# Software-pipelined conv/attention/routing block: order of the GpSimd reciprocal-root steps, and the waits around TensorE's expert-weight product

A Trainium2 kernel in raw Bass, reviewed for correctness before it was run.

## The reference

~~~python
import numpy as np
import jax
import jax.numpy as jnp
def _softmax(x, axis=-1):
    return jax.nn.softmax(x, axis=axis)
def _gelu(x):
    return jax.nn.gelu(x, approximate=True)
def _silu(x):
    return jax.nn.silu(x)
def _sigmoid(x):
    return jax.nn.sigmoid(x)
def _layernorm(x, axis=-1, eps=1e-05):
    m = jnp.mean(x, axis=axis, keepdims=True)
    v = jnp.var(x, axis=axis, keepdims=True)
    return (x - m) / jnp.sqrt(v + eps)
def _scatter_add(tgt, idx, src, axis=0):
    return tgt.at[idx].add(src)
def _segment_sum(src, seg, n):
    return jax.ops.segment_sum(src, seg, n)
kernel_name = 'mk_conv_attn_hybrid_d2_conv_nchw512_r4_95f944'
def setup_inputs(seed: int=0):
    np.random.seed(seed)
    _w = jnp.asarray
    def _rec_inputs():
        import jax
        import jax.numpy as jnp
        _gk = jax.random.key(seed)
        x = -0.000125 + 0.9999 * jax.random.normal(jax.random.fold_in(_gk, 1), (16, 128, 16, 16), jnp.float32)
        return x
    x = _rec_inputs()
    def _L0_conv_setup():
        import jax, jax.numpy as jnp
        import numpy as np
        B, C, H, W, K = (16, 128, 16, 16, 7)
        LN_EPS = 1e-05
        key = jax.random.key(seed)
        ks = jax.random.split(key, 6)
        x = jax.random.normal(ks[0], (B, C, H, W), dtype=jnp.float32)
        K_w = jax.random.normal(ks[1], (K * K, C), dtype=jnp.float32) * 0.02
        K_b = jnp.zeros((K * K,), dtype=jnp.float32)
        conv0_w = jax.random.normal(ks[2], (C, C), dtype=jnp.float32) * 0.02
        conv0_b = jnp.zeros((C,), dtype=jnp.float32)
        ln_w = jnp.ones((C, K, K), dtype=jnp.float32)
        ln_b = jnp.zeros((C, K, K), dtype=jnp.float32)
        conv1_w = jax.random.normal(ks[3], (C, C), dtype=jnp.float32) * 0.02
        conv1_b = jnp.zeros((C,), dtype=jnp.float32)
        return {'x': x, 'K_w': K_w, 'K_b': K_b, 'conv0_w': conv0_w, 'conv0_b': conv0_b, 'ln_w': ln_w, 'ln_b': ln_b, 'conv1_w': conv1_w, 'conv1_b': conv1_b}
    _L0_conv_all = _L0_conv_setup()
    _L0_conv_in = {k: v for k, v in _L0_conv_all.items() if k in ('K_w', 'K_b', 'conv0_w', 'conv0_b', 'ln_w', 'ln_b', 'conv1_w', 'conv1_b')}
    del _L0_conv_all
    def _L1_attn_setup():
        import jax, jax.numpy as jnp
        import numpy as np
        key = jax.random.key(seed)
        x = jax.random.normal(key, (8, 512, 128), dtype=jnp.float32)
        return {'x': x}
    _L1_attn_all = _L1_attn_setup()
    _L1_attn_in = {k: v for k, v in _L1_attn_all.items() if k in ()}
    del _L1_attn_all
    def _L1_ffn_setup():
        import jax, jax.numpy as jnp
        import numpy as np
        B, S, D = (4, 512, 128)
        E, H, K = (8, 256, 2)
        def _moe_forward(x, router_w, router_b, w1, b1, wg, bg, wv, bv, w2, b2):
            b, s, d = x.shape
            xf = x.reshape(-1, d)
            T = xf.shape[0]
            scores = xf @ router_w + router_b
            probs = jax.nn.softmax(scores, axis=-1)
            topk_p, topk_i = jax.lax.top_k(probs, K)
            gates = jnp.zeros((T, E), xf.dtype).at[jnp.arange(T)[:, None], topk_i].set(topk_p)
            h = jnp.einsum('td,edh->teh', xf, w1) + b1[None]
            gated = jax.nn.silu(jnp.einsum('teh,ehf->tef', h, wg) + bg[None]) * (jnp.einsum('teh,ehf->tef', h, wv) + bv[None])
            y = jnp.einsum('tef,efd->ted', gated, w2) + b2[None]
            out = jnp.einsum('ted,te->td', y, gates)
            return out.reshape(b, s, d)
        key = jax.random.key(seed)
        ks = jax.random.split(key, 8)
        s_in = 0.02
        return {'x': jax.random.normal(ks[0], (B, S, D), jnp.float32), 'router_w': jax.random.normal(ks[1], (D, E), jnp.float32) * s_in, 'router_b': jnp.zeros((E,), jnp.float32), 'w1': jax.random.normal(ks[2], (E, D, H), jnp.float32) * s_in, 'b1': jnp.zeros((E, H), jnp.float32), 'wg': jax.random.normal(ks[3], (E, H, H), jnp.float32) * s_in, 'bg': jnp.zeros((E, H), jnp.float32), 'wv': jax.random.normal(ks[4], (E, H, H), jnp.float32) * s_in, 'bv': jnp.zeros((E, H), jnp.float32), 'w2': jax.random.normal(ks[5], (E, H, D), jnp.float32) * s_in, 'b2': jnp.zeros((E, D), jnp.float32)}
    _L1_ffn_all = _L1_ffn_setup()
    _L1_ffn_in = {k: v for k, v in _L1_ffn_all.items() if k in ('router_w', 'router_b', 'w1', 'b1', 'wg', 'bg', 'wv', 'bv', 'w2', 'b2')}
    del _L1_ffn_all
    return {'x': x, 'L0_conv_K_w': _L0_conv_in['K_w'], 'L0_conv_K_b': _L0_conv_in['K_b'], 'L0_conv_conv0_w': _L0_conv_in['conv0_w'], 'L0_conv_conv0_b': _L0_conv_in['conv0_b'], 'L0_conv_ln_w': _L0_conv_in['ln_w'], 'L0_conv_ln_b': _L0_conv_in['ln_b'], 'L0_conv_conv1_w': _L0_conv_in['conv1_w'], 'L0_conv_conv1_b': _L0_conv_in['conv1_b'], 'L1_ffn_router_w': _L1_ffn_in['router_w'], 'L1_ffn_router_b': _L1_ffn_in['router_b'], 'L1_ffn_w1': _L1_ffn_in['w1'], 'L1_ffn_b1': _L1_ffn_in['b1'], 'L1_ffn_wg': _L1_ffn_in['wg'], 'L1_ffn_bg': _L1_ffn_in['bg'], 'L1_ffn_wv': _L1_ffn_in['wv'], 'L1_ffn_bv': _L1_ffn_in['bv'], 'L1_ffn_w2': _L1_ffn_in['w2'], 'L1_ffn_b2': _L1_ffn_in['b2']}
def reference(x, L0_conv_K_w, L0_conv_K_b, L0_conv_conv0_w, L0_conv_conv0_b, L0_conv_ln_w, L0_conv_ln_b, L0_conv_conv1_w, L0_conv_conv1_b, L1_ffn_router_w, L1_ffn_router_b, L1_ffn_w1, L1_ffn_b1, L1_ffn_wg, L1_ffn_bg, L1_ffn_wv, L1_ffn_bv, L1_ffn_w2, L1_ffn_b2):
    import jax
    import jax.numpy as jnp
    def _L0_conv_ref(x, K_w, K_b, conv0_w, conv0_b, ln_w, ln_b, conv1_w, conv1_b):
        import jax, jax.numpy as jnp
        import numpy as np
        B, C, H, W, K = (16, 128, 16, 16, 7)
        LN_EPS = 1e-05
        b, c, h, w = x.shape
        kk = K_w.shape[0]
        k = int(round(kk ** 0.5))
        hw = h * w
        query = x.reshape(b, c, hw)
        key = jnp.einsum('bchw,oc->bohw', x, K_w) + K_b[None, :, None, None]
        key = key.reshape(b, kk, hw).transpose(0, 2, 1)
        key = jax.nn.softmax(key, axis=1)
        filters = jnp.einsum('bcn,bnk->bck', query, key).reshape(b, c, k, k)
        filters = jnp.einsum('bcij,oc->boij', filters, conv0_w) + conv0_b[None, :, None, None]
        mean = jnp.mean(filters, axis=(1, 2, 3), keepdims=True)
        var = jnp.var(filters, axis=(1, 2, 3), keepdims=True)
        filters = (filters - mean) * jax.lax.rsqrt(var + LN_EPS)
        filters = filters * ln_w[None] + ln_b[None]
        filters = jax.nn.relu(filters)
        filters = jnp.einsum('bcij,oc->boij', filters, conv1_w) + conv1_b[None, :, None, None]
        wgt = filters.reshape(b * c, 1, k, k)
        x_r = x.reshape(1, b * c, h, w)
        pad = k // 2
        out = jax.lax.conv_general_dilated(x_r, wgt, window_strides=(1, 1), padding=[(pad, pad), (pad, pad)], feature_group_count=b * c, dimension_numbers=('NCHW', 'OIHW', 'NCHW'))
        return out.reshape(b, c, h, w)
    def _L1_attn_ref(x):
        import jax, jax.numpy as jnp
        import numpy as np
        q = jnp.tanh(x)
        scale = 1.0 / jnp.sqrt(jnp.asarray(x.shape[-1], dtype=x.dtype))
        scores = jnp.einsum('bsd,btd->bst', q, q) * scale
        a = jax.nn.softmax(scores, axis=-1)
        return jnp.einsum('bst,btd->bsd', a, x)
    def _L1_ffn_ref(x, router_w, router_b, w1, b1, wg, bg, wv, bv, w2, b2):
        import jax, jax.numpy as jnp
        import numpy as np
        B, S, D = (4, 512, 128)
        E, H, K = (8, 256, 2)
        def _moe_forward(x, router_w, router_b, w1, b1, wg, bg, wv, bv, w2, b2):
            b, s, d = x.shape
            xf = x.reshape(-1, d)
            T = xf.shape[0]
            scores = xf @ router_w + router_b
            probs = jax.nn.softmax(scores, axis=-1)
            topk_p, topk_i = jax.lax.top_k(probs, K)
            gates = jnp.zeros((T, E), xf.dtype).at[jnp.arange(T)[:, None], topk_i].set(topk_p)
            h = jnp.einsum('td,edh->teh', xf, w1) + b1[None]
            gated = jax.nn.silu(jnp.einsum('teh,ehf->tef', h, wg) + bg[None]) * (jnp.einsum('teh,ehf->tef', h, wv) + bv[None])
            y = jnp.einsum('tef,efd->ted', gated, w2) + b2[None]
            out = jnp.einsum('ted,te->td', y, gates)
            return out.reshape(b, s, d)
        return _moe_forward(x, router_w, router_b, w1, b1, wg, bg, wv, bv, w2, b2)
    def _gn(v, G=32, eps=1e-05):
        B_, C_, H_, W_ = v.shape
        g = v.reshape(B_, G, C_ // G, H_, W_)
        m = jnp.mean(g, axis=(2, 3, 4), keepdims=True)
        s = jnp.var(g, axis=(2, 3, 4), keepdims=True)
        return ((g - m) / jnp.sqrt(s + eps)).reshape(v.shape)
    def _ln_c(v, eps=1e-06):
        m = jnp.mean(v, axis=1, keepdims=True)
        s = jnp.var(v, axis=1, keepdims=True)
        return (v - m) / jnp.sqrt(s + eps)
    def _ln_t(v, eps=1e-05):
        m = jnp.mean(v, axis=-1, keepdims=True)
        s = jnp.var(v, axis=-1, keepdims=True)
        return (v - m) / jnp.sqrt(s + eps)
    def _to_tokens(v):
        B_, C_, H_, W_ = v.shape
        return v.reshape(B_, C_, H_ * W_).transpose(0, 2, 1)
    def _from_tokens(t, like):
        B_, C_, H_, W_ = like.shape
        return t.transpose(0, 2, 1).reshape(B_, C_, H_, W_)
    x = x + _L0_conv_ref(_gn(x), L0_conv_K_w, L0_conv_K_b, L0_conv_conv0_w, L0_conv_conv0_b, L0_conv_ln_w, L0_conv_ln_b, L0_conv_conv1_w, L0_conv_conv1_b)
    t = _to_tokens(x)
    t = t + _L1_attn_ref(_ln_t(t))
    t = t + _L1_ffn_ref(_ln_t(t), L1_ffn_router_w, L1_ffn_router_b, L1_ffn_w1, L1_ffn_b1, L1_ffn_wg, L1_ffn_bg, L1_ffn_wv, L1_ffn_bv, L1_ffn_w2, L1_ffn_b2)
    x = _from_tokens(t, x)
    return x
_drawn_inputs = setup_inputs
def setup_inputs(seed=0):
    import zlib
    import numpy as np
    out = dict(_drawn_inputs(seed))
    spreads = {'L0_conv_K_b': (0.0, 2.0),
     'L0_conv_conv0_b': (0.0, 0.1),
     'L0_conv_ln_w': (1.0, 0.2),
     'L0_conv_ln_b': (0.0, 0.1),
     'L0_conv_conv1_b': (0.0, 0.1),
     'L1_ffn_router_b': (0.0, 0.8),
     'L1_ffn_b1': (0.0, 0.8),
     'L1_ffn_bg': (0.0, 0.8),
     'L1_ffn_bv': (0.0, 0.8),
     'L1_ffn_b2': (0.0, 2.0)}
    factors = {'L1_ffn_router_w': 5.451,
     'L1_ffn_w1': 8.0,
     'L1_ffn_wg': 8.0,
     'L1_ffn_wv': 8.0,
     'L1_ffn_w2': 8.0}
    for name, (base, spread) in spreads.items():
        noise = np.random.default_rng([zlib.crc32(name.encode()), seed]).standard_normal(out[name].shape)
        drawn = base * np.exp(spread * noise) if base else spread * noise
        out[name] = jnp.asarray(drawn.astype(out[name].dtype))
    for name, factor in factors.items():
        out[name] = (out[name] * factor).astype(out[name].dtype)
    return out
~~~

## The kernel before

This version failed with a data race:

~~~text
PsumBankConflict: PSUM bank conflict (core 0): PE WRITE(bank6) and the earlier Activation READ(bank6) both use PSUM bank 6, partitions 0-31, and nothing orders them: the earlier instruction is Activation instruction #6 and engine PE is only synchronized with Activation instructions through #0. Two engines may not access one 2048-byte PSUM bank within the same 32-partition quadrant at the same time, reads included and whether or not their bytes overlap (here partitions 0-127 on Activation and 0-127 on PE): the bank is one single-ported RAM per partition and the hardware does not arbitrate. On trn2 the NEFF runs to completion and NRT reports TRAINIUM_NC_ERROR_TYPE_PSUM_COLLISION (NRT_EXEC_COMPLETED_WITH_ERR, code 1004), a colliding read can return corrupted data and a colliding Activation or DVE write is mostly dropped; measured for every pairing of a PE write, an Activation read or write and a DVE read or write in one block, clean across quadrants and across banks. Order the two with a semaphore wait, or put them on different banks. (neuron-cc's scheduler fences such pairs, in a pass concourse does not run; Tile serializes the accesses to each PSUM bank.)
Prior Instruction I-389 : ACT Activation wait:S[wmul_psum]>=1 out=[dt.float32@w_all_set:[[4096, 128], [1, 512]]] in=[dt.float32@bank6_set:[[512, 128], [1, 512]], 0, 1, 0] func=ActivationFunctionType.Copy  update:S[wmul_done]++1
[cut]
~~~

Parts that the change does not touch are left out, as marked.

~~~python
from contextlib import ExitStack
import numpy as np
import concourse.bass as bass
from concourse import mybir
F32 = mybir.dt.float32
BF16 = mybir.dt.bfloat16
U32 = mybir.dt.uint32
I32 = mybir.dt.int32
ALU = mybir.AluOpType
ACT = mybir.ActivationFunctionType
AX = mybir.AxisListType
P = 128
BATCH, C, SIDE_IN, TAPS = 16, 128, 16, 7
HW = SIDE_IN * SIDE_IN
KK = TAPS * TAPS
KKP = 64
GROUP = C // 32
PAIRS = BATCH // 2
CHUNKS = HW // P
TILES = 2 * CHUNKS
PAIR_TOKENS = 2 * HW
TOKENS = BATCH * HW
EXPERTS, HID = 8, 256
EPS = 1e-5
PAD = TAPS // 2
SIDE = SIDE_IN + PAD
FREQS = (SIDE * SIDE + 1) // 2
HALF = (FREQS + 1) // 2
REGION = TOKENS + P
ROWS = EXPERTS * REGION + P
ROW = C + 4
UNROLL = 8
BLOCKS = -(-(2 * TOKENS // P + EXPERTS - 1) // UNROLL) * UNROLL
SKIP = 1 << 20
# ... lines 35 to 62 left out
WIDTHS = {"ident": P, "group": P, "mean": P, "before": P, "fwd": CHUNKS * 4 * HALF,
          "tapf": 4 * HALF, "inv": 4 * HW}
STARTS = dict(zip(WIDTHS, np.cumsum([0] + list(WIDTHS.values())).tolist()))
CONST_COLS = sum(WIDTHS.values())
# ... lines 67 to 71 left out
def build(nc, a, out):
    ctx = ExitStack()
    def sb(name, shape, dt=F32):
        return ctx.enter_context(nc.sbuf_tensor(name, shape, dt))
    def sem(name):
        return ctx.enter_context(nc.semaphore(name))
    with ctx:
        rows_dram = nc.dram_tensor("rows_dram", (ROWS, ROW), F32, kind="Internal").ap()
        moe_dram = nc.dram_tensor("moe_dram", (2 * TOKENS, C), F32, kind="Internal").ap()
# ... lines 81 to 109 left out
        gn_e2 = sb("gn_e2", [P, 2])
        gn_var = sb("gn_var", [P, 2])
        gn_rstd = sb("gn_rstd", [P, 2, 2])
        gbuf = sb("gbuf", [P, 2, PAIR_TOKENS])
        gt = sb("gt", [P, 2, CHUNKS, 2 * C])
# ... lines 115 to 153 left out
        z2t = sb("z2t", [P, PAIR_TOKENS])
        minus_half = sb("minus_half", [P, TILES])
        iota8 = sb("iota8", [P, EXPERTS])
        dest = sb("dest", [P, PAIRS, TILES, 2], U32)
# ... lines 158 to 171 left out
        banks = [ctx.enter_context(nc.psum_tensor(f"bank{i}", [P, 512], F32)) for i in range(8)]
# ... lines 173 to 183 left out
        gn_avg, gn_dev_done, gn_sq_done, gn_e2_done = sem("gn_avg"), sem("gn_dev_done"), sem("gn_sq_done"), sem("gn_e2_done")
        gn_avg2, gn_var_done, gn_rstd_done = sem("gn_avg2"), sem("gn_var_done"), sem("gn_rstd_done")
        g_done, keys_done, gt_psum, gt_done = sem("g_done"), sem("keys_done"), sem("gt_psum"), sem("gt_done")
        kmax_done, kshift1, kshift_done, kexp_done = sem("kmax_done"), sem("kshift1"), sem("kshift_done"), sem("kexp_done")
        krec_done, kprob_done, pt_psum, pt_done = sem("krec_done"), sem("kprob_done"), sem("pt_psum"), sem("pt_done")
        fraw_psum, fraw_done = sem("fraw_psum"), sem("fraw_done")
        ghat_psum, ghat_done = sem("ghat_psum"), sem("ghat_done")
        wmul_psum, wmul_done = sem("wmul_psum"), sem("wmul_done")
        wbias_psum, wbias_done = sem("wbias_psum"), sem("wbias_done")
        conv0_psum, f0_done, fsum_done = sem("conv0_psum"), sem("f0_done"), sem("fsum_done")
# ... lines 194 to 214 left out
        def stages(i):
            return [p if 0 <= p < PAIRS else None for p in (i, i - 1, i - 2, i - 3)]
        def products(dve, b, q):
            g = ghat[:, b % 2, 2 * q:2 * q + 2, :]
            w = bank_d[q][0:HALF, :].rearrange("p (r c) -> p r c", r=2)
            dve.wait_ge(ghat_done, 2 * b + q + 1)
            dve.wait_ge(what_psum, 2 * b + q + 1)
            if b >= 1:
                dve.wait_ge(conv_psum, b)
            dve.tensor_tensor(prod[:, q, 0:2, :], w, g, ALU.mult)
            dve.tensor_tensor(prod[:, q, 2, :], w[:, 0, :], g[:, 1, :], ALU.mult)
            dve.tensor_tensor(prod[:, q, 3, :], w[:, 1, :], g[:, 0, :], ALU.mult).then_inc(prod_done, 1)
            dve.wait_ge(prod_done, 2 * b + q + 1)
            dve.tensor_tensor(zhat[:, 2 * q, :], prod[:, q, 0, :], prod[:, q, 1, :], ALU.subtract)
            dve.tensor_tensor(zhat[:, 2 * q + 1, :], prod[:, q, 2, :], prod[:, q, 3, :], ALU.add).then_inc(zhat_done, 1)
        def route(dve, d):
            dve.wait_ge(logit_psum, d + 1)
            dve.tensor_tensor(logits[:, :, :], bank_b[:, 0:32].rearrange("p (t e) -> p t e", t=TILES),
                              spread(router_b[:, :], 1, TILES), ALU.add).then_inc(logits_done, 1)
            dve.wait_ge(logits_done, d + 1)
            for t in range(TILES):
                last = dve.max(sorted8[:, t, :], logits[:, t, :])
            last.then_inc(sorted_done, 1)
            dve.wait_ge(sorted_done, d + 1)
            for t in range(TILES):
                last = dve.max_index(index8[:, t, :], sorted8[:, t, :], logits[:, t, :])
            last.then_inc(index_done, 1)
            dve.tensor_tensor(lshift[:, :, :], sorted8[:, :, :], spread(sorted8[:, :, 0], 2, 8), ALU.subtract).then_inc(lshift_done, 1)
            dve.wait_ge(index_done, d + 1)
            for t in range(TILES):
                last = dve.tensor_tensor(chosen[:, t, :, :], spread(iota8[:, :], 1, 2),
                                         spread(index8[:, t, 0:2], 2, EXPERTS), ALU.is_equal)
            last.then_inc(chosen_done, 1)
            dve.wait_ge(chosen_done, d + 1)
            dve.tensor_tensor(either[:, :, :], chosen[:, :, 0, :], chosen[:, :, 1, :], ALU.add).then_inc(either_done, 1)
            dve.wait_ge(lexp_done, d + 1)
            dve.reduce_sum(lsum[:, :], lexp[:, :, :], AX.X).then_inc(lsum_done, 1)
            dve.wait_ge(lsum_done, d + 1)
            dve.reciprocal(lrec[:, :], lsum[:, :]).then_inc(lrec_done, 1)
            dve.wait_ge(lrec_done, d + 1)
            dve.tensor_tensor(row[:, d % 2, :, :, C], lexp[:, :, 0:2], spread(lrec[:, :], 2, 2), ALU.mult)
            dve.wait_ge(rank_psum, d + 1)
            if d == 0:
                dve.wait_ge(iota_ready, 2 + CHUNKS)
            else:
                dve.wait_ge(base_done, d)
            dve.tensor_tensor(base[:, (d + 1) % 2, :], base[:, d % 2, :], bank_b[:, 96:96 + EXPERTS], ALU.add).then_inc(base_done, 1)
            dve.tensor_tensor(pos[:, :, :], bank_b[:, 64:96].rearrange("p (t e) -> p t e", t=TILES),
                              spread(base[:, d % 2, :], 1, TILES), ALU.add).then_inc(pos_done, 1)
            dve.wait_ge(pos_done, d + 1)
            for k in range(2):
                last = dve.tensor_tensor(posk[:, :, k, :], chosen[:, :, k, :], pos[:, :, :], ALU.mult)
            last.then_inc(posk_done, 1)
            dve.wait_ge(posk_done, d + 1)
            dve.reduce_sum(slotf[:, :], posk[:, :, :, :].rearrange("p t k e -> p (t k) e"), AX.X).then_inc(slotf_done, 1)
            dve.wait_ge(slotf_done, d + 1)
            dve.tensor_copy(slot[:, d % 2, :], slotf[:, :]).then_inc(row_done, 1)
        with nc.Block() as block:
            @block.sync
            def _(sp):
                def load_x(p):
                    sp.dma_start(xc[:, p % 2, :].rearrange("c (b n) -> c b n", b=2),
                                 a["x"][2 * p:2 * p + 2].rearrange("b c n -> c b n")).then_inc(ld_x[p % 2], 16)
                def load_w(e):
                    sp.dma_start(wgv[:, e % 2, :, 0:HID],
                                 a["wg"][e].rearrange("(h p) f -> p h f", p=P)).then_inc(ld_w[e % 2], 16)
                    sp.dma_start(wgv[:, e % 2, :, HID:2 * HID],
                                 a["wv"][e].rearrange("(h p) f -> p h f", p=P)).then_inc(ld_w[e % 2], 16)
                    sp.dma_start(w1t[:, e % 2, :, :],
                                 a["w1t"][e].rearrange("(h p) d -> p h d", p=P)).then_inc(ld_w[e % 2], 16)
                load_x(0)
                sp.dma_start(const[:, 0:STARTS["fwd"]], a["const"][:, 0:STARTS["fwd"]]).then_inc(ld_c1, 16)
                sp.dma_start(small[:, :], a["small"]).then_inc(ld_c1, 16)
                load_x(1)
                load_w(0)
                sp.dma_start(const[:, STARTS["fwd"]:CONST_COLS], a["const"][:, STARTS["fwd"]:CONST_COLS]).then_inc(ld_c2, 16)
                sp.dma_start(xt[:, 0:2], a["xt"][:, 0:2]).then_inc(ld_c2, 16)
                load_w(1)
                sp.dma_start(xt[:, 2:PAIRS], a["xt"][:, 2:PAIRS]).then_inc(ld_c2, 16)
                sp.dma_start(w2_all[:, :], a["w2"]).then_inc(ld_b, 16)
                for p in range(2, PAIRS):
                    sp.wait_ge(g_done, p - 1)
                    load_x(p)
                    sp.wait_ge(wbias_psum, p - 1)
                    load_w(p)
            @block.gpsimd
            def _(pool):
                pool.memset(minus_half[:, :], -0.5)
                pool.memset(row[:, :, :, :, C:ROW], 0.0)
                pool.iota(iota8[:, :], pattern=[[1, EXPERTS]], base=0, channel_multiplier=0,
                          allow_small_or_imprecise_dtypes=True).then_inc(iota_ready, 1)
                pool.iota(base[:, 0, :], pattern=[[REGION, EXPERTS]], base=0, channel_multiplier=0,
                          allow_small_or_imprecise_dtypes=True).then_inc(iota_ready, 1)
                for h in range(CHUNKS):
                    pool.iota(dest[:, :, h * 2:h * 2 + 2, :],
                              pattern=[[PAIR_TOKENS, PAIRS], [HW, 2], [TOKENS, 2]],
                              base=h * P, channel_multiplier=1).then_inc(iota_ready, 1)
                pool.wait_ge(iota_ready, 2 + CHUNKS)
                for i in range(rounds):
                    n, pa, b, d = stages(i)
                    if n is not None:
                        pool.wait_ge(gn_var_done, n + 1)
                        if n >= 2:
                            pool.wait_ge(g_done, n - 1)
                        pool.tensor_tensor(gn_rstd[:, n % 2, :], gn_var[:, :], minus_half[:, 0:2], ALU.pow).then_inc(gn_rstd_done, 1)
                    if d is not None:
                        pool.wait_ge(ln_var_done, d + 1)
                        pool.tensor_tensor(ln_rstd[:, :], ln_var[:, :], minus_half[:, :], ALU.pow).then_inc(ln_rstd_done, 1)
                    if b is not None:
                        pool.wait_ge(fvar_done, b + 1)
                        pool.tensor_tensor(frstd[:, :], fvar[:, :], minus_half[:, 0:2], ALU.pow).then_inc(frstd_done, 1)
                    if d is not None:
                        pool.wait_ge(ln2_var_done, d + 1)
                        pool.tensor_tensor(ln2_rstd[:, :], ln2_var[:, :], minus_half[:, :], ALU.pow).then_inc(ln2_rstd_done, 1)
                        pool.wait_ge(row_done, d + 1)
                        for t in range(TILES):
                            for k in range(2):
                                pool.indirect_dma_start(
                                    rows_dram, bass.IndirectOffsetOnAxis(ap=slot[:, d % 2, 2 * t + k:2 * t + k + 1], axis=0),
                                    row[:, d % 2, t, k, :], None).then_inc(sent[d % 2], 16)
            @block.scalar
            def _(act):
                act.dma_start(c1_b[:, :], a["c1_b"].partition_broadcast(KK)).then_inc(ld_b, 16)
                act.dma_start(router_b[:, :], a["router_b"].partition_broadcast(P)).then_inc(ld_b, 16)
                act.dma_start(b1c[:, :], a["b1c"]).then_inc(ld_b, 16)
                act.dma_start(bgv[:, :], a["bgv"]).then_inc(ld_b, 16)
                act.dma_start(b2[:, :], a["b2"]).then_inc(ld_b, 16)
                for i in range(rounds):
                    n, pa, b, d = stages(i)
                    if pa is not None:
                        act.wait_ge(gt_psum, pa + 1)
                        if pa >= 2:
                            act.wait_ge(fraw_psum, pa - 1)
                            act.wait_ge(ghat_psum, 2 * (pa - 1))
                        act.activation(gt[:, pa % 2, :, :].rearrange("p h c -> p (h c)"), bank_t[:, :], ACT.Copy).then_inc(gt_done, 1)
                    if d is not None:
                        act.wait_ge(zt_psum, d + 1)
                        if d >= 1:
                            act.wait_ge(score_psum, 2 * d)
                        act.activation(qt[:, :], bank_t[:, :], ACT.Tanh).then_inc(qt_done, 1)
                    if n is not None:
                        act.wait_ge(wmul_psum, n + 1)
                        act.activation(w_all[:, n * 2 * HID:(n + 1) * 2 * HID], bank_d0[:, :], ACT.Copy).then_inc(wmul_done, 1)
                    if pa is not None:
                        act.wait_ge(kshift_done, pa + 1)
                        if pa >= 1:
                            act.wait_ge(kprob_done, pa)
                        act.activation(kexp[:, :], bank_k[:, 0:HW], ACT.Exp, bias=kshift[:, 0:1], accum_out=ktot[:, 0:1]).then_inc(kexp_done, 1)
                    if d is not None:
                        for s in range(2):
                            act.wait_ge(score_psum, 2 * d + s + 1)
                            if d >= 1 and s == 0:
                                act.wait_ge(attn_psum, d)
                                act.wait_ge(arec_done, d)
                            for h in range(CHUNKS):
                                act.activation(e_attn[:, s, h, :], bank_s[s][:, h * HW:(h + 1) * HW], ACT.Exp,
                                               scale=float(C) ** -0.5, accum_out=asum[:, s, h:h + 1]).then_inc(e_done, 1)
                    if pa is not None:
                        for q in range(2):
                            act.wait_ge(ghat_psum, 2 * pa + q + 1)
                            if pa >= 2 and q == 0:
                                act.wait_ge(prod_done, 2 * (pa - 1))
                            act.activation(ghat[:, pa % 2, 2 * q:2 * q + 2, :].rearrange("p r c -> p (r c)"),
                                           bank_s[q][0:HALF, :], ACT.Copy).then_inc(ghat_done, 1)
                    if d is not None:
                        act.wait_ge(z2t_psum, d + 1)
                        if d >= 1:
                            act.wait_ge(logit_psum, d)
                        act.activation(z2t[:, :], bank_t[:, :], ACT.Copy).then_inc(z2t_done, 1)
                        act.wait_ge(lshift_done, d + 1)
                        if d >= 1:
                            act.wait_ge(row_done, d)
                        act.activation(lexp[:, :, :].rearrange("p t e -> p (t e)"),
                                       lshift[:, :, :].rearrange("p t e -> p (t e)"), ACT.Exp).then_inc(lexp_done, 1)
            @block.vector
            def _(dve):
                dve.memset(ones[:, :], 1.0)
                dve.wait_ge(ld_c1, 32)
                dve.tensor_copy(before[:, :], cst("before")).then_inc(const_ready, 1)
                def layer_norm_stats(src, raw, mv, var, raw_done, mv_done, var_done, p):
                    for t in range(TILES):
                        last = dve.bn_stats(raw[:, t, :], src[:, t, :])
                    last.then_inc(raw_done, 1)
                    dve.wait_ge(raw_done, p + 1)
                    for t in range(TILES):
                        last = dve.bn_aggr(mv[:, t, :], raw[:, t, :])
                    last.then_inc(mv_done, 1)
                    dve.wait_ge(mv_done, p + 1)
                    dve.tensor_scalar(var[:, :], mv[:, :, 1], EPS, None, ALU.add).then_inc(var_done, 1)
                for i in range(rounds):
                    n, pa, b, d = stages(i)
                    if pa is not None:
                        dve.wait_ge(gn_rstd_done, pa + 1)
                        if pa >= 2:
                            dve.wait_ge(keys_done, pa - 1)
                            dve.wait_ge(gt_psum, pa - 1)
                        for s in range(2):
                            last = dve.tensor_scalar(gbuf[:, pa % 2, s * HW:(s + 1) * HW], xc[:, pa % 2, s * HW:(s + 1) * HW],
                                                     gn_mean[:, pa % 2, s:s + 1], gn_rstd[:, pa % 2, s:s + 1],
                                                     ALU.subtract, ALU.mult)
                        last.then_inc(g_done, 1)
                    if d is not None:
                        dve.wait_ge(t1_done, d + 1)
                        layer_norm_stats(t1[:, d % 2], ln_raw, ln_mv, ln_var, ln_raw_done, ln_mv_done, ln_var_done, d)
                    if b is not None:
                        dve.wait_ge(conv0_psum, b + 1)
                        dve.tensor_scalar(f0[:, :, :], bank_b[:, 0:2 * KK].rearrange("p (s k) -> p s k", s=2), c0_b, None, ALU.add).then_inc(f0_done, 1)
                        dve.wait_ge(f0_done, b + 1)
                        dve.reduce_sum(fsum[:, :], f0[:, :, :], AX.X).then_inc(fsum_done, 1)
                    if pa is not None:
                        dve.wait_ge(keys_done, pa + 1)
                        if pa >= 1:
# ... lines 427 to 480 left out
                    if n is not None:
                        dve.wait_ge(gn_avg2, n + 1)
                        dve.tensor_scalar(gn_var[:, :], bank_d1[:, 4:6], EPS, None, ALU.add).then_inc(gn_var_done, 1)
                    if b is not None:
                        dve.wait_ge(frstd_done, b + 1)
                        dve.wait_ge(flw_done, b + 1)
                        for s in range(2):
                            last = dve.scalar_tensor_tensor(fln[:, s, :], flw[:, s, :], frstd[:, s:s + 1], ln_b, ALU.mult, ALU.add)
                        last.then_inc(fln_done, 1)
                        dve.wait_ge(fln_done, b + 1)
                        dve.tensor_scalar(frelu[:, :, :], fln[:, :, :], 0.0, None, ALU.max).then_inc(frelu_done, 1)
                    if pa is not None:
                        dve.wait_ge(fraw_psum, pa + 1)
                        if pa >= 2:
                            dve.wait_ge(conv0_psum, pa - 1)
                        dve.tensor_copy(fraw[:, pa % 2, :, :], bank_k[:, 0:2 * KKP].rearrange("p (s k) -> p s k", s=2)[:, :, 0:KK]).then_inc(fraw_done, 1)
                    if n is not None:
                        dve.wait_ge(wbias_psum, n + 1)
                        if n == 0:
                            dve.wait_ge(ld_b, 96)
                        dve.tensor_tensor(bias_col[:, 4 * n:4 * n + 4], bank_d1[:, 8:12], bgv[:, 4 * n:4 * n + 4], ALU.add).then_inc(wbias_done, 1)
                    if b is not None:
                        dve.wait_ge(filt_psum, b + 1)
                        if b >= 1:
                            dve.wait_ge(what_psum, 2 * b)
                        dve.tensor_tensor(filt[:, :, :], bank_b[0:KK, 256:512].rearrange("k (s c) -> k s c", s=2),
                                          spread(c1_b[:, :], 1, 2), ALU.add).then_inc(filt_done, 1)
                    if d is not None:
                        dve.wait_ge(e_done, 4 * (d + 1))
                        dve.reciprocal(arec[:, :, :], asum[:, :, :]).then_inc(arec_done, 1)
                        dve.wait_ge(arec_done, d + 1)
                        dve.wait_ge(attn_psum, d + 1)
                        for t in range(TILES):
                            h, s = divmod(t, 2)
                            last = dve.scalar_tensor_tensor(t2[:, d, t, :], bank_o[:, t * C:(t + 1) * C], arec[:, s, h:h + 1],
                                                            t1[:, d % 2, t, :], ALU.mult, ALU.add)
                        last.then_inc(t2_done, 1)
                        dve.wait_ge(t2_done, d + 1)
                        layer_norm_stats(t2[:, d], ln2_raw, ln2_mv, ln2_var, ln2_raw_done, ln2_mv_done, ln2_var_done, d)
                    if b is not None:
                        products(dve, b, 0)
                    if d is not None:
                        dve.wait_ge(ln2_rstd_done, d + 1)
                        if d >= 2:
                            dve.wait_ge(sent[d % 2], 16 * 8 * (d // 2))
                        for t in range(TILES):
                            last = dve.tensor_scalar(row[:, d % 2, t, 0, 0:C], t2[:, d, t, :], ln2_mv[:, t, 0:1], ln2_rstd[:, t:t + 1],
                                                     ALU.subtract, ALU.mult)
                        last.then_inc(z2_done, 1)
                    if b is not None:
                        products(dve, b, 1)
                    if d is not None:
                        dve.wait_ge(z2_done, d + 1)
                        dve.tensor_copy(row[:, d % 2, :, 1, 0:C], row[:, d % 2, :, 0, 0:C])
                        if d == 0:
                            dve.wait_ge(iota_ready, 2 + CHUNKS)
                        dve.tensor_copy(row[:, d % 2, :, :, C + 1:C + 2].bitcast(U32), dest[:, d, :, :].rearrange("p t (k o) -> p t k o", o=1))
                    if d is not None:
                        route(dve, d)
                    if b is not None:
                        dve.wait_ge(conv_psum, b + 1)
                        if b >= 2:
                            dve.wait_ge(t2_done, b - 1)
                        if b == 0:
                            dve.wait_ge(ld_c2, 48)
                        dve.tensor_tensor(t1[:, b % 2, :, :].rearrange("p t c -> p (t c)"), bank_o[:, :],
                                          xt[:, b, :, :].rearrange("p t c -> p (t c)"), ALU.add).then_inc(t1_done, 1)
            @block.tensor
            def _(pe):
                pe.wait_ge(ld_c1, 32)
                pe.wait_ge(const_ready, 1)
                for i in range(rounds):
                    n, pa, b, d = stages(i)
                    if pa is not None:
                        pe.wait_ge(g_done, pa + 1)
                        if pa >= 3:
                            pe.wait_ge(z2t_done, pa - 2)
                        elif pa >= 1:
                            pe.wait_ge(gt_done, pa)
                        for h in range(CHUNKS):
                            for s in range(2):
                                last = pe.transpose(bank_t[:, h * 2 * C + s * C:h * 2 * C + (s + 1) * C],
                                                    gbuf[:, pa % 2, s * HW + h * P:s * HW + (h + 1) * P], ident)
                        last.then_inc(gt_psum, 1)
                        if pa >= 1:
                            pe.wait_ge(fraw_done, pa)
                        for s in range(2):
                            last = pe.matmul(bank_k[s * KKP:(s + 1) * KKP, 0:HW], kw_t, gbuf[:, pa % 2, s * HW:(s + 1) * HW], start=True, stop=True)
                        last.then_inc(keys_done, 1)
                    if b is not None:
                        pe.wait_ge(fraw_done, b + 1)
                        if i - 4 >= 0:
                            pe.wait_ge(pos_done, i - 3)
                        if b >= 1:
                            pe.wait_ge(filt_done, b)
                        pe.matmul(bank_b[:, 0:2 * KK], c0_t, fraw[:, b % 2, :, :].rearrange("p s k -> p (s k)"), start=True, stop=True).then_inc(conv0_psum, 1)
                    if n is not None:
                        pe.wait_ge(ld_w[n % 2], 48 * (n // 2 + 1))
                        if i >= 3:
                            pe.wait_ge(prod_done, 2 * (i - 2))
                        for h in range(2):
                            last = pe.matmul(bank_d0[:, :], w1t[:, n % 2, h, :], wgv[:, n % 2, h, :], start=(h == 0), stop=(h == 1))
                        last.then_inc(wmul_psum, 1)
                    if d is not None:
                        pe.wait_ge(z_done, d + 1)
                        if pa is not None:
                            pe.wait_ge(gt_done, pa + 1)
                        if pa is None and d >= 1:
                            pe.wait_ge(z2t_done, d)
                        for t in range(TILES):
                            h, s = divmod(t, 2)
                            last = pe.transpose(bank_t[:, s * HW + h * P:s * HW + (h + 1) * P], z[:, t, :], ident)
                        last.then_inc(zt_psum, 1)
                    if b is not None:
                        pe.wait_ge(fsum_done, b + 1)
                        pe.matmul(bank_b[:, 128:130], mean_all, fsum[:, :], start=True, stop=True).then_inc(fmean_psum, 1)
                    if n is not None:
                        pe.wait_ge(gn_mv_done, n + 1)
                        if n >= 1:
                            pe.wait_ge(wbias_done, n)
                        if i >= 3:
                            pe.wait_ge(prod_done, 2 * (i - 2))
                        pe.matmul(bank_d1[:, 0:2], group_avg, gn_mv[:, n % 2, :, 0], start=True, stop=True).then_inc(gn_avg, 1)
                    if d is not None:
                        pe.wait_ge(qt_done, d + 1)
                        pe.wait_ge(ghat_done, 2 * min(i - 1, PAIRS))
                        if d >= 1:
                            pe.wait_ge(e_done, 4 * d)
                        for s in range(2):
                            for h in range(CHUNKS):
                                last = pe.matmul(bank_s[s][:, h * HW:(h + 1) * HW], qt[:, s * HW + h * P:s * HW + (h + 1) * P],
                                                 qt[:, s * HW:(s + 1) * HW], start=True, stop=True)
                            last.then_inc(score_psum, 1)
                    if b is not None:
                        pe.wait_ge(fsqs_done, b + 1)
                        pe.matmul(bank_b[:, 132:134], mean_all, fsqs[:, :], start=True, stop=True).then_inc(fvar_psum, 1)
                    if n is not None:
                        pe.wait_ge(gn_e2_done, n + 1)
                        pe.matmul(bank_d1[:, 4:6], group_avg, gn_e2[:, :], start=True, stop=True).then_inc(gn_avg2, 1)
                    if pa is not None:
                        pe.wait_ge(kprob_done, pa + 1)
                        for h in range(CHUNKS):
                            last = pe.transpose(bank_k[:, HW + h * P:HW + (h + 1) * P], kprob[:, h * P:(h + 1) * P], ident)
                        last.then_inc(pt_psum, 1)
                    if d is not None:
                        pe.wait_ge(e_done, 4 * (d + 1))
                        pe.wait_ge(t1_done, min(i - 2, PAIRS))
                        for h in range(CHUNKS):
                            for s in range(2):
                                for k in range(CHUNKS):
                                    last = pe.matmul(bank_o[:, (h * 2 + s) * C:(h * 2 + s + 1) * C], e_attn[:, s, k, h * P:(h + 1) * P],
                                                     z[:, k * 2 + s, :], start=(k == 0), stop=(k == CHUNKS - 1))
                        last.then_inc(attn_psum, 1)
                    if n is not None:
                        pe.wait_ge(gn_var_done, n + 1)
                        if n == 0:
                            pe.wait_ge(ld_b, 96)
                        for q in range(4):
                            for h in range(2):
                                last = pe.matmul(bank_d1[:, 8 + q:9 + q], wgv[:, n % 2, h, q * P:(q + 1) * P], b1c[:, 2 * n + h:2 * n + h + 1],
                                                 start=(h == 0), stop=(h == 1))
                        last.then_inc(wbias_psum, 1)
                    if b is not None:
                        pe.wait_ge(frelu_done, b + 1)
                        for s in range(2):
                            last = pe.matmul(bank_b[0:KK, 256 + s * C:256 + (s + 1) * C], frelu[:, s, :], c1_t, start=True, stop=True)
                        last.then_inc(filt_psum, 1)
                    if pa is not None:
                        pe.wait_ge(pt_done, pa + 1)
                        pe.wait_ge(gt_done, pa + 1)
                        for s in range(2):
                            for h in range(CHUNKS):
                                last = pe.matmul(bank_k[:, s * KKP:(s + 1) * KKP], gt[:, pa % 2, h, s * C:(s + 1) * C],
                                                 pt[:, h, s * KKP:(s + 1) * KKP], start=(h == 0), stop=(h == CHUNKS - 1))
                        last.then_inc(fraw_psum, 1)
                    if b is not None:
                        pe.wait_ge(filt_done, b + 1)
                        if b == 0:
                            pe.wait_ge(ld_c2, 48)
                        pe.wait_ge(wmul_done, min(i + 1, PAIRS))
                        pe.wait_ge(wbias_done, min(i + 1, PAIRS))
                        if b >= 1:
                            pe.wait_ge(prod_done, 2 * b)
                        for q in range(2):
                            for r in range(2):
                                last = pe.matmul(bank_d[q][0:HALF, r * 2 * C:(r + 1) * 2 * C], tapf[0:KK, 2 * q + r, :],
                                                 filt[:, :, :].rearrange("k s c -> k (s c)"), start=True, stop=True)
                            last.then_inc(what_psum, 1)
                    if pa is not None:
                        if pa == 0:
                            pe.wait_ge(ld_c2, 48)
                        for q in range(2):
                            if d is not None:
                                pe.wait_ge(e_done, 4 * d + 2 * (q + 1))
                            elif pa >= 1:
                                pe.wait_ge(ghat_done, 2 * (pa - 1) + q + 1)
                            for r in range(2):
                                for h in range(CHUNKS):
                                    last = pe.matmul(bank_s[q][0:HALF, r * 2 * C:(r + 1) * 2 * C], fwd[:, h, 2 * q + r, :],
                                                     gt[:, pa % 2, h, :], start=(h == 0), stop=(h == CHUNKS - 1))
                            last.then_inc(ghat_psum, 1)
# ... lines 682 to 717 left out
def experts(nc, ctx, sb, sem, a, out, g):
# ... lines 719 to 721 left out
    E, NB, U = EXPERTS, BLOCKS, UNROLL
    NTHR = TOKENS // P
    ZERO = EXPERTS * REGION
# ... lines 725 to 765 left out
    S = {n: sem("moe_" + n) for n in names}
# ... lines 767 to 968 left out
def kernel(**inputs):
# ... lines 970 to 1002 left out
    aps = {k: nc.dram_tensor("in_" + k, v.shape, mybir.dt.from_np(v.dtype), kind="ExternalInput").ap() for k, v in arrays.items()}
    out = nc.dram_tensor("out", (TOKENS, C), F32, kind="ExternalOutput").ap()
# ... lines 1005 to 1008 left out
~~~

## The change

The block runs four pairs at different stages in each round, so group norm, key softmax, filter convolution and attention overlap across engines. The revision orders TensorE's next `w1 @ [wg wv]` product behind ScalarE's evacuation of the previous one from the shared PSUM bank. It also has GpSimd compute the attention layer norm's and the filter norm's reciprocal roots before the next pair's group-norm root, which is the order in which VectorE produces and needs them.

~~~diff
--- before.py
+++ after.py
@@ -311,19 +311,19 @@
                               base=h * P, channel_multiplier=1).then_inc(iota_ready, 1)
                 pool.wait_ge(iota_ready, 2 + CHUNKS)
                 for i in range(rounds):
                     n, pa, b, d = stages(i)
+                    if d is not None:
+                        pool.wait_ge(ln_var_done, d + 1)
+                        pool.tensor_tensor(ln_rstd[:, :], ln_var[:, :], minus_half[:, :], ALU.pow).then_inc(ln_rstd_done, 1)
+                    if b is not None:
+                        pool.wait_ge(fvar_done, b + 1)
+                        pool.tensor_tensor(frstd[:, :], fvar[:, :], minus_half[:, 0:2], ALU.pow).then_inc(frstd_done, 1)
                     if n is not None:
                         pool.wait_ge(gn_var_done, n + 1)
                         if n >= 2:
                             pool.wait_ge(g_done, n - 1)
                         pool.tensor_tensor(gn_rstd[:, n % 2, :], gn_var[:, :], minus_half[:, 0:2], ALU.pow).then_inc(gn_rstd_done, 1)
-                    if d is not None:
-                        pool.wait_ge(ln_var_done, d + 1)
-                        pool.tensor_tensor(ln_rstd[:, :], ln_var[:, :], minus_half[:, :], ALU.pow).then_inc(ln_rstd_done, 1)
-                    if b is not None:
-                        pool.wait_ge(fvar_done, b + 1)
-                        pool.tensor_tensor(frstd[:, :], fvar[:, :], minus_half[:, 0:2], ALU.pow).then_inc(frstd_done, 1)
                     if d is not None:
                         pool.wait_ge(ln2_var_done, d + 1)
                         pool.tensor_tensor(ln2_rstd[:, :], ln2_var[:, :], minus_half[:, :], ALU.pow).then_inc(ln2_rstd_done, 1)
                         pool.wait_ge(row_done, d + 1)
@@ -577,8 +577,10 @@
                     if n is not None:
                         pe.wait_ge(ld_w[n % 2], 48 * (n // 2 + 1))
                         if i >= 3:
                             pe.wait_ge(prod_done, 2 * (i - 2))
+                        if n >= 1:
+                            pe.wait_ge(wmul_done, n)
                         for h in range(2):
                             last = pe.matmul(bank_d0[:, :], w1t[:, n % 2, h, :], wgv[:, n % 2, h, :], start=(h == 0), stop=(h == 1))
                         last.then_inc(wmul_psum, 1)
                     if d is not None:
~~~

## The check

The check is the build for the chip, then a run in the instruction-level simulator with its race detector on. The run must end, and the outputs must be finite and agree with the reference within bounds. The ways it can end:

A. it passes
B. a data race: two accesses to the same memory (SBUF, PSUM or DRAM) that nothing orders, a PSUM bank conflict among them
C. a semaphore race: a wait that different increments can meet, or an increment or clear that is not ordered with a wait and can change what the wait sees
D. deadlock or hang: instructions wait on each other for ever, whether the build finds the cycle, the simulator stops, or the run times out
E. NaN or inf turns up in an output or on the way
F. wrong values: finite, but they differ from the reference by more than the check allows
G. a read of memory that was never written or still holds another tile's data, or an access out of bounds
H. the build refuses the kernel: no space, an operand or instruction that the hardware rules do not allow, or a check of the builder such as low-precision accumulation
I. the chip stops the program with an error

## The review, before the run

In round i the stages are n=i, pa=i-1, b=i-2 and d=i-3.

**bank_d0, the reported conflict.** TensorE writes `wmul(n)`, ScalarE copies it to `w_all`, TensorE writes `what` q=0, and VectorE reads that in `products`.
- Rounds 1 and 2 had no ScalarE-to-TensorE edge before the next product. `pe.wait_ge(wmul_done, n)` now supplies it: count 1 in round 1, count 2 in round 2.
- From round 3, `prod_done >= 2*(i-2)` covers products of b=i-3.
- `what` waits for `wmul_done` and `wbias_done` at `min(i + 1, PAIRS)`, and for `prod_done` at `2*b`.
- The new wait cannot cycle. `wmul(n-1)` on ScalarE needs only TensorE work of round n-1.

The Trainium skill's PSUM page counts disjoint columns of one bank and quadrant as colliding, so every bank needs this check.

**Other banks.**
- bank_d1: `gn_avg` waits for `wbias_done >= n` and the products. `wbias` waits for `gn_var_done`. `what` waits for `wbias_done`. Safe.
- bank_t: `gt` waits for `z2t_done >= pa-2`, which is the previous round's d, or for `gt_done` in early rounds. `zt` waits for `gt_done`, or for `z2t_done >= d` in rounds 9 and 10. Safe.
- bank_k: keys wait for `fraw_done`, `pt` for `kprob_done`, and `fraw` for `pt_done`. The ScalarE read follows VectorE's maximum through `kshift_done`. Safe.
- bank_s: scores wait for `ghat_done >= 2*min(i-1, PAIRS)` and `e_done >= 4*d`. `ghat` waits for `e_done >= 4*d+2*(q+1)`, or for the previous `ghat_done`. Safe.
- bank_b: `conv0` waits for `pos_done >= i-3` and `filt_done >= b`. The later steps chain through `fsum_done`, `fsqs_done`, `frelu_done` and `filt_done`. Safe where visible.
- bank_o: attention waits for `t1_done >= min(i-2, PAIRS)`. The convolution's wait for `t2_done` is in omitted lines.

**GpSimd order.** Round 3 is the first with all four stages.
- `gn_var_done` follows `gn_avg2`, which TensorE issues after `zt`. `zt` needs `z_done`, and z should need `ln_rstd`.
- With the group-norm root first, that chain closes on itself. With `ln_rstd`, then `frstd`, then `gn_rstd`, it opens.
- `fvar` must precede VectorE's `frstd_done` wait, which comes straight after `gn_var`. `gn_rstd` is needed only in the next round.
- `ln2_rstd` comes after all three, and VectorE asks for it later than `frstd`, in the same round.

**SBUF reuse across the move.**
- `gn_var` is rewritten only after `gn_rstd_done` of the previous pair. `gn_rstd[n%2]` still waits for `g_done >= n-1`.
- `frstd` and `ln_rstd` are rewritten after newer VectorE counts that follow their last readers.
- `gt`, `gbuf`, `fraw` and `ghat` alternate by parity, with waits on pair pa-2. `filt`, `zhat`, `kexp`, `qt` and `lexp` wait for their consumers.

**Semaphores.**
- `ld_b` totals 16 from SP plus 80 from ScalarE, so 96. `ld_c1` totals 32 and `ld_c2` totals 48. Each is waited on only at its full total.
- `ld_w` gains 48 per load by parity, and reloading waits for `wbias_psum >= p-1`.
- `sent` gains 128 per pair. Reuse at d>=2 waits for `128*(d//2)`.

**Values.**
- `w1t` as stationary against `wgv` gives w1·[wg wv], accumulated over both halves. The bias columns are closed groups in sequence.
- Attention scores are bounded by tanh, so the exponent is safe without a maximum.

**Least trust.** The omitted VectorE lines between the key maximum and `gn_var` deserve the least trust. If `krec` stood before z, then `kexp` (behind `qt` on ScalarE) would wait on z and round 3 would hang. TensorE's order (`zt`, `fmean`, `gn_avg`, `fvar`, `gn_avg2`, `pt`) suggests z comes first. The reported race arose in round 1, so that report vouches for neither the later rounds nor the experts phase.

Chances: A 60, B 13, C 3, D 11, E 2, F 6, G 3, H 1, I 1.

Forecast: A

## The result

The version passed the check.

## Why

The failed run settles one half of the change. The report names a ScalarE read with `wait:S[wmul_psum]>=1` and output `w_all`. By `act.wait_ge(wmul_psum, n + 1)` that is the copy for n = 0. TensorE's next product into that bank is the one for n = 1, in round 1. In round 1, up to there, TensorE waits only on `g_done` and `ld_w`, and none of its printed round 0 waits names `wmul_done`, which agrees with "only synchronized with Activation instructions through #0".

**The new wait.** `pe.wait_ge(wmul_done, n)` asks for 1 in round 1, which is exactly the copy that raced.
- It cannot hang in rounds 1 and 2, where it could first bind. The round 0 copy needs only `wmul_psum` at 1. In round 1 ScalarE first needs `gt_psum` at 1, then `wmul_psum` at 2. TensorE issues both before it reaches round 2.
- From round 3 it is already met. In round i - 1 TensorE passed `pe.wait_ge(wmul_done, min(i + 1, PAIRS))`, which in that round's own terms asks for i, and n = i.
- A count of `n + 1` would hang. The wait stands before the matmul, and the copy it would ask for needs that matmul's increment. A count of `n - 1` would ask for 0 in round 1 and bring the race back. Neither was run.

**The rest of the two shared banks.** The product for the filter spectrum overwrites `bank_d0` and `bank_d1`.
- It waits for `wmul_done` and `wbias_done`. In round 2 both ask for 3, so ScalarE's copies and VectorE's bias additions for n = 0 to 2 are finished.
- The `min` matters in round 8. There are only 8 increments, and a bare `i + 1` would ask for 9 and never return (not run).
- In the other direction, `pe.wait_ge(prod_done, 2 * (i - 2))` asks for 2 in round 3, so both `products` calls of b = 0 have read before n = 3 writes.

**The GpSimd order.** In the new code `ln_rstd` stands before `gn_rstd`. Round 3 is the first round in which d exists.
- On TensorE, `pe.wait_ge(z_done, d + 1)` stands before the matmul that increments `gn_avg2`. On VectorE, `gn_var` waits for `gn_avg2`.
- With the old order, GpSimd would stand at `gn_var_done` before issuing `ln_rstd`. If `z` is built from `ln_rstd`, as its name and place suggest, `z` could not appear, and the three engines would wait in a ring.
- The new order removes that ring. `gn_rstd` is not consumed until the next round's `dve.wait_ge(gn_rstd_done, pa + 1)`.
- `frstd` must be out before VectorE's `frstd_done` wait, which follows `gn_var` directly. It now stands second.

**The other banks.** In round 3 the scores ask for `ghat_done` at 4, which is pairs 0 and 1. The spectrum that follows them into `bank_s[q]` asks for `e_done` at 2 and then 4, one step per half. In round 9 `bank_t` has no `pa`, and `pe.wait_ge(z2t_done, d)` takes over with 6.

**Not settled.** The old GpSimd order never got past the race, so a hang under it was not run, and neither edit was run alone. The VectorE lines that build `z`, `fvar` and `krec`, and the experts phase, are left out above. That they are ordered and right rests on the pass. The pass shows no margin on the values.

## On a chip

The pass says the modelled accesses are ordered and the simulated values agree. It does not show that the ScalarE `Exp` and `Tanh` tables or GpSimd's `pow` give equally close values on silicon. For `Exp` the Trainium skill's ScalarE page measures errors up to 165 ULP over inputs in [1,2); for `pow` nothing is shown.

## The review in hindsight

The forecast was right, and the deciding step was to follow the GpSimd order through other engines. It noted that `gn_avg2` is issued after `zt`, that `zt` needs `z_done`, and that the old order "closes on itself" while the new one opens it. It also checked that the new wait adds no cycle.

One sentence was too strong: "Rounds 1 and 2 had no ScalarE-to-TensorE edge before the next product." That holds for round 1. For round 2, TensorE has already passed `pe.wait_ge(kprob_done, pa + 1)` in round 1. By the names `kprob` descends from `kexp`, and ScalarE issues `kexp` after the `w_all` copy of that round. If the left-out VectorE lines wait on `kexp_done`, an indirect edge was there. The printed report shows only the round 1 case.

The argument "needs only TensorE work of round n-1" also leaves out the VectorE work behind that TensorE work, such as `z_done` behind the `qt` Tanh that precedes the `w_all` copy once d exists. It does no harm, since the wait is already met from round 3. The caution about the left-out VectorE lines was fair; the pass shows that they caused no hang in this run.

## What to carry to other kernels

When several results share a PSUM bank, check every write against the last read by each other engine in the first pipeline rounds, where waits guarded by `if i >= 3` do not yet apply. The Trainium skill's PSUM page counts simultaneous accesses by two engines to one bank and quadrant as colliding even at disjoint columns. The race report shown here names one conflict, so trace the later rounds for hangs separately, and test each added wait count against the increments that the other engines can reach while the waiting engine stands at that wait.
